# A change to a kernel

A Trainium2 kernel in raw Bass. Each change is traced through the code before it is run; then its result is given, and at the end why.

## The inputs

From the reference program:

~~~python
kernel_name = 'mk_gnn_preln_d2_gnn_r8_a18b32'
~~~

The reference program's inputs, by name, type and shape:

~~~text
x: float32 [6250, 64]
src: int32 [200000]
dst: int32 [200000]
edge_attr_16: float32 [200000, 16]
L0_gnn_msg_w: float32 [3, 144, 64]
L0_gnn_msg_b: float32 [3, 64]
L0_gnn_upd_w: float32 [3, 128, 64]
L0_gnn_upd_b: float32 [3, 64]
L1_gnn_W1: float32 [64, 128]
L1_gnn_b1: float32 [128]
L1_gnn_W2: float32 [128, 64]
L1_gnn_b2: float32 [64]
L1_gnn_t: float32 [1]
~~~

## The kernel

This version passes the check below. Parts that the changes do not touch are left out, as marked.

~~~python
from contextlib import ExitStack
import concourse.bass as bass
from concourse import mybir
P = 128
N = 6250
D = 64
ED = 16
E = 200000
LAYERS = 3
H1 = 128
NT = -(-N // P)
NP = NT * P
K = 4
UE = P * K
TURNS = -(-E // (2 * UE * 4))
UNITS = 4 * TURNS
HALF = UNITS * UE
EP = 2 * HALF
ROW = 256
ROWS = EP // ROW
KEEP_W = EP // P
GROUPS = [(c, min(4, NT - c)) for c in range(0, NT, 4)]
NG = len(GROUPS)
START_ROWS = EP + NP
ZW = START_ROWS * D // P // 64
EPS_LN = 1e-5
EPS_MSG = 1e-7
FAR = 1.0e38
WEIGHTS_CLEAR = 5
CREDIT = 4
F32 = mybir.dt.float32
I32 = mybir.dt.int32
U8 = mybir.dt.uint8
ALU = mybir.AluOpType
ACT = mybir.ActivationFunctionType
AX = mybir.AxisListType
assert START_ROWS * D == P * 64 * ZW and ZW <= 2 * 2 * K * 2 * D
def done(w):
    return w + 1 + CREDIT
def freed(w, slots):
    return w - slots + 1 + CREDIT
def build(nc, x, src, dst, dst_before, dst_last, attr, msg_w, msg_b, upd_w, upd_b, w1, b1, w2, b2, t, out):
    with ExitStack() as ctx:
        def sb(name, shape, dt=F32):
            return ctx.enter_context(nc.sbuf_tensor(name, shape, dt))
        def ps(name):
            return [ctx.enter_context(nc.psum_tensor(f"{name}{i}", [P, 512], F32)) for i in range(2)]
        def sem(name):
            return ctx.enter_context(nc.semaphore(name))
        table = nc.dram_tensor("table", (NP, D), F32).ap()
        start_rows = nc.dram_tensor("start_rows", (START_ROWS, D), F32).ap()
        sums = nc.dram_tensor("sums", (EP, D), F32).ap()
        numden = nc.dram_tensor("numden", (EP, 2 * D), F32).ap()
        maxima = nc.dram_tensor("maxima", (2 * D, HALF), F32).ap()
        keep_d = nc.dram_tensor("keep_d", (EP,), U8).ap()
        bounds_d = nc.dram_tensor("bounds_d", (NP + 1,), F32).ap()
        keep = sb("keep", [P, HALF], U8)
        nodes = sb("nodes", [P, NT, 2 * D])
        big = sb("big", [P, NT * 2 * D])
        ab = big[:, :].rearrange("p (c f) -> p c f", c=NT)
        res = sb("res", [P, NT, D])
        G = sb("G", [P, 4, K, 2, D])
        V = sb("V", [P, 2, K, 2, D])
# ... lines 64 to 69 left out
        idx = sb("idx", [P, 4, 2 * K], I32)
        wtab = sb("wtab", [D, 3 * D])
        wc = sb("wc", [2 * ED, 2 * D])
        wu = sb("wu", [2 * D, D])
        mb_all = sb("mb_all", [P, 2 * D])
        ub_col = sb("ub_col", [D, 1])
        w1_sb = sb("w1_sb", [D, H1])
# ... lines 77 to 82 left out
        def row_wide(tile):
            return tile[:, :, :].rearrange("p r e -> p (r e)")[:, 0:ROWS]
# ... lines 85 to 89 left out
        before = sb("before", [P, NT])
# ... lines 91 to 102 left out
        mean = sb("mean", [P, NT])
        var = sb("var", [P, NT])
        std = sb("std", [P, NT])
        zero_col = sb("zero_col", [1, 1])
        psN, psB, psV, psS = ps("psN"), ps("psB"), ps("psV"), ps("psS")
        HB = NT * D
        def run_max(r, a, b):
            return big[:, r * HB + a:r * HB + b]
        def logit(r):
            return big[:, r * HB + 520:r * HB + 520 + UE]
        def expo(r):
            return big[:, r * HB + 1040:r * HB + 1040 + 2 * UE]
        def weighted(r):
            return big[:, r * HB + 2064:r * HB + 2064 + UE]
        psM = psB + psN
        def update_columns(g):
            return V[:, g % 2].rearrange("p k h f -> p (k h f)")
        def table_columns(g):
            return afill[:, g % 2, :]
        def table_bank(g, c):
            return (psS, psV)[c // 2][g % 2]
        def after(i, j):
            return (i, j + 1) if j < 3 else (i + 1, 0)
        def ahead(i, j):
            return (i, j - 1) if j > 0 else (i - 1, 3)
        x_loaded = sem("x_loaded")
        dst_loaded = sem("dst_loaded")
        last_loaded = sem("last_loaded")
        zero_ready = sem("zero_ready")
        cleared = sem("cleared")
        consts_ready = sem("consts_ready")
        ids_ready = sem("ids_ready")
        v_step = sem("v_step")
        rows_found = sem("rows_found")
        row_got = [sem(f"row_got{i}") for i in range(4)]
        row_counted = sem("row_counted")
        upto_ready = sem("upto_ready")
        bounds_stored = sem("bounds_stored")
        bounds_loaded = sem("bounds_loaded")
        seam_parts = sem("seam_parts")
        seam_reduced = sem("seam_reduced")
        index_ready = sem("index_ready")
        keep_ready = sem("keep_ready")
        keep_stored = sem("keep_stored")
        keep_loaded = sem("keep_loaded")
        var_ready = sem("var_ready")
        std_ready = sem("std_ready")
        h_ready = sem("h_ready")
        table_weights_in = sem("table_weights_in")
        edge_weights_in = sem("edge_weights_in")
        upd_weights_in = sem("upd_weights_in")
        mlp_loaded = sem("mlp_loaded")
        tab_turned = sem("tab_turned")
        tab_copied = sem("tab_copied")
        tab_mult = sem("tab_mult")
        ab_ready = sem("ab_ready")
        table_stored = sem("table_stored")
        scattered = sem("scattered")
        seam_got = sem("seam_got")
# ... lines 162 to 176 left out
        so_ready = sem("so_ready")
        s_stored = [sem(f"s_stored{j}") for j in range(2)]
        reset = sem("reset")
        agg_got = [sem(f"agg_got{g}") for g in range(NG)]
# ... lines 181 to 185 left out
        upd_copied = sem("upd_copied")
        upd_mult = sem("upd_mult")
        x_kept = sem("x_kept")
        identity_copied = sem("identity_copied")
        msg_ready = sem("msg_ready")
        logit_ready = sem("logit_ready")
        pen_ready = sem("pen_ready")
        carry_ready = sem("carry_ready")
        max_ready = sem("max_ready")
        fall_ready = sem("fall_ready")
        ln_step = sem("ln_step")
        diff_ready = sem("diff_ready")
        exp_ready = sem("exp_ready")
        weighted_ready = sem("weighted_ready")
        den_ready = sem("den_ready")
        max_stored = [sem(f"max_stored{j}") for j in range(2)]
        seam_parts_in = sem("seam_parts_in")
        seam_joined = sem("seam_joined")
        seam_patched = sem("seam_patched")
        res_ready = sem("res_ready")
        seam_diff = sem("seam_diff")
        seam_exp = sem("seam_exp")
        fin_turned = sem("fin_turned")
        fin_copied = sem("fin_copied")
        fin_hidden = sem("fin_hidden")
        fin_relu = sem("fin_relu")
        fin_mult = sem("fin_mult")
        fin_done = sem("fin_done")
        out_stored = sem("out_stored")
        src_u = src.rearrange("(u p k) -> u p k", p=P, k=2 * K)
        attr_u = attr.rearrange("c (u e) -> u c e", e=UE)
        start_u = start_rows[0:EP, :].rearrange("(h u p k) f -> h u p k f", h=2, p=P, k=K)
        sums_u = sums.rearrange("(h u p k) f -> h u p (k f)", h=2, p=P, k=K)
        numden_u = numden.rearrange("(h u p k) f -> h u p (k f)", h=2, p=P, k=K)
        max_u = maxima.rearrange("f (u e) -> u f e", e=UE)
        clear_v = start_rows.rearrange("(p r) f -> p (r f)", p=P).rearrange("p (a z) -> p a z", z=ZW)
        x_v = x.rearrange("(p c) f -> p c f", p=P)
        out_v = out.rearrange("(p c) f -> p c f", p=P)
        table_v = table.rearrange("(p c) f -> p c f", p=P)
        def by_k(tile, k):
            return tile.rearrange("c (p k) -> c k p", k=K)[:, k, :]
        block = ctx.enter_context(nc.Block())
        @block.sync
        def _(sp):
            sp.dma_start(big[:, 0:KEEP_W].bitcast(I32), dst.rearrange("(p e) -> p e", p=P)).then_inc(dst_loaded, 16)
            sp.dma_start(big[:, 2048:2048 + KEEP_W].bitcast(I32), dst_before.rearrange("(p e) -> p e", p=P)).then_inc(dst_loaded, 16)
            sp.dma_start(row_wide(pre).bitcast(I32), dst_last.partition_broadcast(P)).then_inc(last_loaded, 16)
            sp.dma_start(res[:, :, :], x_v).then_inc(x_loaded, 16)
            sp.dma_start(w1_sb[:, :], w1).then_inc(mlp_loaded, 16)
            sp.dma_start(w2_sb[:, :], w2).then_inc(mlp_loaded, 16)
            sp.dma_start(b1_col[:, :], b1.rearrange("(p a) -> p a", a=1)).then_inc(mlp_loaded, 16)
            sp.dma_start(b2_row[:, :], b2.rearrange("(a n) -> a n", a=1)).then_inc(mlp_loaded, 16)
            sp.dma_start(t_col[:, :], t.partition_broadcast(P)).then_inc(mlp_loaded, 16)
            sp.wait_ge(keep_ready, 1)
            sp.dma_start(keep_d.rearrange("(p e) -> p e", p=P), big[:, 4096:4096 + KEEP_W // 4].bitcast(U8)).then_inc(keep_stored, 16)
            sp.wait_ge(keep_stored, 16)
            for h in range(2):
                for q in range(4):
                    a, w = q * (HALF // 4), HALF // 4
                    sp.dma_start(keep[D * h:D * h + D, a:a + w],
                                 keep_d[h * HALF + a:h * HALF + a + w].partition_broadcast(D)).then_inc(keep_loaded, 16)
            sp.wait_ge(v_step, 1)
            sp.dma_start(bounds_d[0:1].rearrange("(a b) -> a b", a=1), zero_col[:, :]).then_inc(bounds_stored, 16)
            sp.wait_ge(upto_ready, 1)
            sp.dma_start(bounds_d[1:NP + 1].rearrange("(p c) -> p c", p=P), upto[:, :]).then_inc(bounds_stored, 16)
            sp.wait_ge(bounds_stored, 32)
            sp.dma_start(before[:, :], bounds_d[0:NP].rearrange("(p c) -> p c", p=P)).then_inc(bounds_loaded, 16)
            def load_idx(w, i, j):
                sp.wait_ge(b_ready, freed(w, 4))
                sp.dma_start(idx[:, j, :], src_u[i * 4 + j]).then_inc(idx_ready[j], 16)
            def table_weights(l):
                sp.dma_start(wtab[:, 0:D], msg_w[l, 0:D, :]).then_inc(table_weights_in, 16)
                sp.dma_start(wtab[:, D:2 * D], msg_w[l, D:2 * D, :]).then_inc(table_weights_in, 16)
                sp.dma_start(mb_all[:, 0:D], msg_b[bass.ds(l, 1), :].broadcast_to([P, D])).then_inc(table_weights_in, 16)
            def round_edges(l):
                sp.wait_ge(tab_mult, l * NG + NG)
                sp.dma_start(wc[0:ED, 0:D], msg_w[l, 2 * D:2 * D + ED, :]).then_inc(edge_weights_in, 16)
                sp.dma_start(wc[ED:2 * ED, D:2 * D], msg_w[l, 2 * D:2 * D + ED, :]).then_inc(edge_weights_in, 16)
                sp.dma_start(wu[:, :], upd_w[l, :, :]).then_inc(upd_weights_in, 16)
                sp.dma_start(ub_col[:, :], upd_b[bass.ds(l, 1), :].rearrange("a f -> f a")).then_inc(upd_weights_in, 16)
                for g, (c0, n) in enumerate(GROUPS):
                    sp.wait_ge(ab_ready, l * NG + g + 1)
                    sp.dma_start(table_v[:, c0:c0 + n, :], ab[:, c0:c0 + n, D:2 * D]).then_inc(table_stored, 16)
                if not isinstance(l, int):
                    table_weights(l + 1)
                sp.wait_ge(seam_got, l * 16 + 16)
                sp.dma_start(start_rows[HALF:HALF + 1, :], seam_row[0:1, :]).then_inc(seam_stored, 16)
                with sp.Fori(0, TURNS) as i:
                    for j in range(4):
                        w = (l * TURNS + i) * 4 + j
                        load_idx(w, i, j)
                        sp.wait_ge(b_ready, freed(w, 2))
                        sp.dma_start(At[:, j % 2, :], attr_u[i * 4 + j]).then_inc(attr_ready[j % 2], 16)
                        sp.wait_ge(seam_stored, l * 16 + 16)
                        sp.wait_ge(v_turned, freed(w, 2))
                        for h in range(2):
                            sp.dma_start(V[:, j % 2, :, h, :], start_u[h, i * 4 + j]).then_inc(v_ready[j % 2], 16)
                for r in range(2):
                    sp.wait_ge(s_stored[r], l * (64 * TURNS) + (64 * TURNS + 32))
                sp.dma_start(seam_sum[:, :], sums[HALF - 1, :].partition_broadcast(P)).then_inc(seam_loaded, 16)
            sp.wait_ge(v_step, WEIGHTS_CLEAR)
            table_weights(0)
            with sp.Fori(0, LAYERS - 1) as l:
                round_edges(l)
            round_edges(LAYERS - 1)
            for g, (c0, n) in enumerate(GROUPS):
                sp.wait_ge(msg_ready, g + 1)
                sp.dma_start(table_v[:, c0:c0 + n, :], ab[:, c0:c0 + n, 0:D]).then_inc(table_stored, 16)
            with sp.Fori(0, TURNS) as i:
                for j in range(4):
                    load_idx((i + LAYERS * TURNS) * 4 + j, i, j)
            W = (LAYERS + 1) * UNITS
            for r in range(2):
                sp.wait_ge(s_stored[r], 32 * (1 + W // 2))
                sp.wait_ge(max_stored[r], 16 * (1 + UNITS // 2))
            column = sp.value_load(seam_i[0:1, 1:2], min_val=0, max_val=HALF - 1)
            last_row = numden[HALF:EP, :][bass.ds(column, 1), :].rearrange("a (q f) -> a q f", q=2)
            sp.dma_start(seam_part0, numden[HALF - 1:HALF, :].rearrange("a (q f) -> a q f", q=2)).then_inc(seam_parts_in, 16)
            sp.dma_start(seam_part1, last_row).then_inc(seam_parts_in, 16)
            sp.dma_start(seam_max[:, 0, :], maxima[0:D, HALF - 1:HALF].rearrange("f a -> a f"),
                         allow_slow_non_contiguous=True).then_inc(seam_parts_in, 16)
            sp.dma_start(seam_max[:, 1, :], maxima[D:2 * D, bass.ds(column, 1)].rearrange("f a -> a f"),
                         allow_slow_non_contiguous=True).then_inc(seam_parts_in, 16)
            sp.wait_ge(seam_joined, 1)
            sp.dma_start(last_row, seam_part1).then_inc(seam_patched, 16)
            for g, (c, n) in enumerate(GROUPS):
                sp.wait_ge(fin_done, g + 1)
                sp.dma_start(out_v[:, c:c + n, :], res[:, c:c + n, :]).then_inc(out_stored, 16)
            sp.wait_ge(out_stored, 16 * NG)
        @block.gpsimd
        def _(pool):
            pool.iota(node_i[:, :], pattern=[[1, NT]], base=0, channel_multiplier=NT).then_inc(ids_ready, 1)
            pool.memset(ident[:, :], 0.0).then_inc(ids_ready, 1)
            pool.wait_ge(ids_ready, 2)
            pool.affine_select(out=ident[:, :], in_=ident[:, :], compare_op=ALU.not_equal, fill=1.0, base=0,
                               pattern=[[-1, P]], channel_multiplier=1).then_inc(consts_ready, 1)
            pool.wait_ge(rows_found, 1)
            dst_rows = dst.rearrange("(a b) -> a b", b=ROW)
            for c in range(NT):
                if c >= 4:
                    pool.wait_ge(row_counted, c - 3)
                pool.indirect_dma_start(
                    out=G[:, c % 4].rearrange("p k h f -> p (k h f)")[:, 0:ROW].bitcast(I32), out_offset=None, in_=dst_rows,
                    in_offset=bass.IndirectOffsetOnAxis(ap=row_i[:, c:c + 1], axis=0)).then_inc(row_got[c % 4], 16)
            pool.wait_ge(seam_parts, 1)
            pool.partition_all_reduce(seam_all[:, :], seam_part[:, :], P, bass.bass_isa.ReduceOp.add).then_inc(seam_reduced, 1)
            pool.wait_ge(index_ready, 2)
            pool.wait_ge(cleared, 16 * 2)
            for r in range(2):
                pool.wait_ge(max_stored[r], 16)
                pool.wait_ge(s_stored[r], 32)
            def fetch(w, j):
                pool.wait_ge(idx_ready[j], (w - j) * 4 + 16)
                pool.sem_inc(pool_turn, 1)
                for k in range(K):
                    for h in range(2):
                        pool.indirect_dma_start(
                            out=G[:, j, k, h, :], out_offset=None, in_=table,
                            in_offset=bass.IndirectOffsetOnAxis(ap=idx[:, j, 2 * k + h:2 * k + h + 1], axis=0))\
                            .then_inc(gathered[j], 16)
            def round_edges(l):
                for g, (c0, n) in enumerate(GROUPS):
                    pool.wait_ge(ab_ready, l * NG + g + 1)
                    pool.sem_inc(pool_turn, 1)
                    for c in range(c0, c0 + n):
                        pool.indirect_dma_start(
                            out=start_rows, out_offset=bass.IndirectOffsetOnAxis(ap=start_i[:, c:c + 1], axis=0),
                            in_=ab[:, c, 0:D], in_offset=None).then_inc(scattered, 16)
                pool.wait_ge(scattered, l * (16 * NT) + 16 * NT)
                pool.sem_inc(pool_turn, 1)
                pool.indirect_dma_start(
                    out=seam_row[:, :], out_offset=None, in_=start_rows,
                    in_offset=bass.IndirectOffsetOnAxis(ap=seam_i[:, 0:1], axis=0)).then_inc(seam_got, 16)
                pool.wait_ge(table_stored, l * (16 * NG) + 16 * NG)
                pool.sem_inc(pool_turn, 1)
                with pool.Fori(0, TURNS) as i:
                    for j in range(4):
                        fetch((l * TURNS + i) * 4 + j, j)
                for r in range(2):
                    pool.wait_ge(s_stored[r], l * (64 * TURNS) + (64 * TURNS + 32))
                pool.sem_inc(pool_turn, 1)
                for g, (c0, n) in enumerate(GROUPS):
                    for c in range(c0, c0 + n):
                        pool.indirect_dma_start(
                            out=nodes[:, c, D:2 * D], out_offset=None, in_=sums,
                            in_offset=bass.IndirectOffsetOnAxis(ap=end_i[:, c:c + 1], axis=0)).then_inc(agg_got[g], 16)
            with pool.Fori(0, LAYERS - 1) as l:
                round_edges(l)
            round_edges(LAYERS - 1)
            pool.wait_ge(table_stored, 16 * NG * (LAYERS + 1))
            with pool.Fori(0, TURNS) as i:
                for j in range(4):
                    fetch((i + LAYERS * TURNS) * 4 + j, j)
            W = (LAYERS + 1) * UNITS
            for r in range(2):
                pool.wait_ge(s_stored[r], 32 * (1 + W // 2))
                pool.wait_ge(max_stored[r], 16 * (1 + UNITS // 2))
            pool.wait_ge(seam_patched, 16)
            for g, (c0, n) in enumerate(GROUPS):
                for c in range(c0, c0 + n):
                    pool.indirect_dma_start(
                        out=ab[:, c, :], out_offset=None, in_=numden,
                        in_offset=bass.IndirectOffsetOnAxis(ap=end_i[:, c:c + 1], axis=0)).then_inc(agg_got[g], 16)
        @block.scalar
        def _(act):
            act.wait_ge(zero_ready, 1)
            act.wait_ge(last_loaded, 16)
            act.wait_ge(dst_loaded, 32)
            act.wait_ge(x_loaded, 16)
            zeros = So[:, :, :].rearrange("p r f -> p (r f)")[:, 0:ZW].unsqueeze(1)
            for q in range(8):
                s = s_stored[q % 2] if q < 4 else max_stored[q % 2] if q < 6 else cleared
                act.dma_start(clear_v[:, 8 * q:8 * q + 8, :], zeros.broadcast_to([P, 8, ZW])).then_inc(s, 16)
            for s in (m_ready, so_ready, logit_ready, pen_ready, exp_ready):
                act.sem_inc(s, CREDIT)
            act.wait_ge(var_ready, 1)
            nc.scalar.activation(std[:, :], var[:, :], ACT.Sqrt).then_inc(std_ready, 1)
            def columns(turned, copied, bank, tile, base, g, used=None):
                n = GROUPS[g][1]
                rows = D if tile is table_columns else P
                act.wait_ge(turned, base + g + 1)
                if g >= 2:
                    act.wait_ge(used, base + g - 1)
                nc.scalar.activation(tile(g)[0:rows, 0:n * P], bank[g % 2][0:rows, 0:n * P], ACT.Copy).then_inc(copied, 1)
            def store_slot(w, j):
                act.wait_ge(s_stored[j % 2], (w - j) * 16 + 32 * (j // 2) + 32)
            for g in range(NG):
                columns(tab_turned, tab_copied, psN, table_columns, 0, g, tab_mult)
            def round_edges(l):
                with act.Fori(0, TURNS) as i:
                    for j in range(4):
                        w, r = (l * TURNS + i) * 4 + j, j % 2
                        act.wait_ge(pre_ready, done(w))
                        act.wait_ge(s_ready, freed(w, 2))
                        nc.scalar.activation(m[:, r, :], pre[:, r, :], ACT.Relu).then_inc(m_ready, 1)
                        act.wait_ge(s_turned, done(w))
                        store_slot(w, j)
                        rows = So[:, r, 0:2 * K * D].rearrange("p (h k f) -> p k h f", h=2, k=K)
                        nc.scalar.activation(rows, psS[r][:, :].rearrange("p (k h f) -> p k h f", k=K, h=2),
                                             ACT.Copy).then_inc(so_ready, 1)
                        act.wait_ge(so_ready, done(w))
                        for h in range(2):
                            act.dma_start(sums_u[h, i * 4 + j], So[:, r, h * K * D:(h + 1) * K * D]).then_inc(s_stored[r], 16)
            def update_and_table(l, g):
                n = GROUPS[g][1]
                act.wait_ge(upd_mult, l * NG + g + 1)
                if g >= 2:
                    act.wait_ge(tab_mult, l * NG + (NG + g - 1))
                nc.scalar.activation(table_columns(g)[0:D, 0:n * P], psB[g % 2][0:D, 0:n * P], ACT.Relu,
                                     bias=ub_col[:, 0:1]).then_inc(tab_copied, 1)
            def keep_rows(l, g):
                c0, n = GROUPS[g]
                act.wait_ge(ab_ready, l * NG + (NG + g + 1))
                for a in range(0, n, 2):
                    b = min(2, n - a)
                    ins = nc.scalar.activation(
                        nodes[:, c0 + a:c0 + a + b, 0:D],
                        table_bank(g, a)[:, 0:3 * D * b].rearrange("p (c f) -> p c f", c=b)[:, :, 2 * D:3 * D], ACT.Copy)
                ins.then_inc(x_kept, 1)
            with act.Fori(0, LAYERS - 1) as l:
                round_edges(l)
                for s in range(NG + 2):
                    if s < NG:
                        columns(upd_turned, upd_copied, psN, update_columns, l * NG, s, upd_mult)
                    if 1 <= s < NG + 1:
                        update_and_table(l, s - 1)
# ... lines 452 to 454 left out
            for s in range(NG + 2):
                if s < NG:
                    columns(upd_turned, upd_copied, psN, update_columns, (LAYERS - 1) * NG, s, upd_mult)
                if 1 <= s < NG + 1:
                    update_and_table(LAYERS - 1, s - 1)
                if s >= 2:
                    c0, n = GROUPS[s - 2]
                    act.wait_ge(var_ready, s)
                    nc.scalar.activation(std[:, c0:c0 + n], var[:, c0:c0 + n], ACT.Sqrt).then_inc(std_ready, 1)
            act.wait_ge(mlp_loaded, 80)
            def front(i, j):
                v, r = i * 4 + j, j % 2
                act.wait_ge(b_ready, done(v + LAYERS * UNITS))
                act.wait_ge(diff_ready, freed(v, 2))
                nc.scalar.activation(logit(r), psM[j][:, :], ACT.Copy, scale=t_col[:, 0:1]).then_inc(logit_ready, 1)
                nc.scalar.activation(pre[:, r, :], keep[:, bass.ds(v * UE, UE)], ACT.Copy,
                                     scale=FAR, bias=-FAR).then_inc(pen_ready, 1)
            def middle(i, j):
                v, r = i * 4 + j, j % 2
                act.wait_ge(diff_ready, done(v))
                nc.scalar.activation(expo(r), expo(r), ACT.Exp).then_inc(exp_ready, 1)
                act.wait_ge(max_ready, done(v))
                act.dma_start(max_u[v], run_max(r, 1, UE + 1)).then_inc(max_stored[r], 16)
            def back(i, j):
                v, r = i * 4 + j, j % 2
                w = v + LAYERS * UNITS
                act.wait_ge(s_turned, done(w))
                store_slot(w, j)
                rows = So[:, r, :].rearrange("p (h k q f) -> p q k h f", h=2, k=K, q=2)
                for q, bank in ((0, psS[r]), (1, psV[r])):
                    ins = nc.scalar.activation(rows[:, q], bank[:, :].rearrange("p (k h f) -> p k h f", k=K, h=2), ACT.Copy)
                ins.then_inc(so_ready, 1)
                act.wait_ge(so_ready, done(w))
                for h in range(2):
                    act.dma_start(numden_u[h, v], So[:, r, h * K * 2 * D:(h + 1) * K * 2 * D]).then_inc(s_stored[r], 16)
            def turn(i, first=False, last=False):
                for j in range(4):
                    if not (last and j == 3):
                        front(*after(i, j))
                    middle(i, j)
                    if not (first and j == 0):
                        back(*ahead(i, j))
            front(0, 0)
            turn(0, first=True)
            with act.Fori(1, TURNS - 1) as i:
                turn(i)
# ... lines 501 to 504 left out
            for g, (c0, n) in enumerate(GROUPS):
                columns(fin_turned, fin_copied, psN, update_columns, 0, g, fin_hidden)
                act.wait_ge(fin_hidden, g + 1)
                if g >= 2:
# ... lines 509 to 512 left out
        def _(pe):
# ... lines 514 to 516 left out
            def turn_nodes(turned, copied, bank, base, g):
                c0, n = GROUPS[g]
                if g >= 2:
                    pe.wait_ge(copied, base + g - 1)
                for c in range(n):
                    ins = pe.transpose(bank[g % 2][:, c * P:(c + 1) * P], nodes[:, c0 + c, :], ident[:, :])
                ins.then_inc(turned, 1)
            def make_table(base, g, last=False):
                pe.wait_ge(tab_copied, base + g + 1)
                if last:
                    if g >= 2:
# ... lines 528 to 532 left out
                for c in range(GROUPS[g][1]):
                    x_t = table_columns(g)[0:D, c * P:(c + 1) * P]
                    if last:
                        ins = pe.matmul(psS[g % 2][:, c * D:(c + 1) * D], x_t, ident[0:D, 0:D], start=True, stop=True)
                    else:
                        ins = pe.matmul(table_bank(g, c)[:, c % 2 * 3 * D:(c % 2 + 1) * 3 * D], x_t, wtab[:, :],
                                        start=True, stop=True)
                ins.then_inc(tab_mult, 1)
            def update(l, g):
                n = GROUPS[g][1]
                pe.wait_ge(upd_copied, l * NG + g + 1)
                if g >= 2:
                    pe.wait_ge(tab_copied, l * NG + (NG + g - 1))
                pe.matmul(psB[g % 2][0:D, 0:n * P], wu[:, :], update_columns(g)[:, 0:n * P], start=True, stop=True)\
                    .then_inc(upd_mult, 1)
            pe.wait_ge(h_ready, 1)
            pe.wait_ge(v_step, WEIGHTS_CLEAR)
            pe.wait_ge(table_weights_in, 48)
            pe.wait_ge(identity_copied, 1)
            for s in range(NG + 1):
                if s < NG:
                    turn_nodes(tab_turned, tab_copied, psN, 0, s)
                if s >= 1:
                    make_table(0, s - 1)
            def round_edges(l):
                pe.wait_ge(edge_weights_in, l * 32 + 32)
                pe.wait_ge(ab_ready, l * NG + NG)
                pe.sem_inc(pe_turn, 1)
                with pe.Fori(0, TURNS) as i:
                    for j in range(4):
                        w, r = (l * TURNS + i) * 4 + j, j % 2
                        pe.wait_ge(v_ready[r], (w - j) * 16 + 32 * (j // 2) + 32)
                        pe.wait_ge(filled, freed(w, 2))
                        for k in range(K):
                            ins = pe.transpose(by_k(psV[r][:, :], k), V[:, r, k].rearrange("p h f -> p (h f)"), ident[:, :])
                        ins.then_inc(v_turned, 1)
                        pe.wait_ge(attr_ready[r], (w - j) * 8 + 16 * (j // 2) + 16)
                        pe.wait_ge(pre_ready, freed(w, 2))
                        pe.matmul(psB[r][:, :], wc[:, :], At[:, r, :], start=True, stop=False)
                        pe.wait_ge(gathered[j], (w - j) * 32 + 128)
                        for k in range(K):
                            ins = pe.matmul(by_k(psB[r][:, :], k), G[:, j, k].rearrange("p h f -> p (h f)"), ident[:, :],
                                            start=False, stop=(k == K - 1))
                        ins.then_inc(b_ready, 1)
                        pe.wait_ge(s_ready, done(w))
                        pe.wait_ge(so_ready, freed(w, 2))
                        for k in range(K):
                            ins = pe.transpose(psS[r][:, k * P:(k + 1) * P], by_k(sT[:, r, :], k), ident[:, :])
                        ins.then_inc(s_turned, 1)
            with pe.Fori(0, LAYERS - 1) as l:
                round_edges(l)
                for s in range(NG + 2):
                    if s < NG:
                        pe.wait_ge(agg_ready, l * NG + s + 1)
                        turn_nodes(upd_turned, upd_copied, psN, l * NG, s)
                    if s == 1:
                        pe.wait_ge(upd_weights_in, l * 32 + 32)
                        pe.wait_ge(table_weights_in, l * 48 + 96)
                    if 1 <= s < NG + 1:
                        update(l, s - 1)
# ... lines 593 to 598 left out
            for s in range(NG + 2):
                if s < NG:
                    pe.wait_ge(agg_ready, (LAYERS - 1) * NG + s + 1)
                    turn_nodes(upd_turned, upd_copied, psN, (LAYERS - 1) * NG, s)
                if 1 <= s < NG + 1:
                    update(LAYERS - 1, s - 1)
# ... lines 605 to 607 left out
            def front(i, j):
                v = i * 4 + j
                pe.wait_ge(gathered[j], i * 128 + (LAYERS * TURNS * 128 + 128))
                pe.wait_ge(weighted_ready, freed(v, 4))
                pe.wait_ge(logit_ready, freed(v, 4))
                for k in range(K):
                    ins = pe.transpose(by_k(psM[j][:, :], k), G[:, j, k].rearrange("p h f -> p (h f)"), ident[:, :])
                ins.then_inc(b_ready, 1)
            def back(i, j):
                w, r = i * 4 + j + LAYERS * UNITS, j % 2
                pe.wait_ge(s_ready, done(w))
                pe.wait_ge(so_ready, freed(w, 2))
                for tile, bank in ((sT, psS[r]), (afill, psV[r])):
                    for k in range(K):
                        ins = pe.transpose(bank[:, k * P:(k + 1) * P], by_k(tile[:, r, :], k), ident[:, :])
                ins.then_inc(s_turned, 1)
            def turn(i, last=False):
                for j in range(4):
                    if not (last and j >= 2):
                        front(*after(*after(i, j)))
                    back(i, j)
# ... lines 629 to 634 left out
            for g, (c0, n) in enumerate(GROUPS):
                if g == 0:
                    pe.wait_ge(agg_ready, LAYERS * NG + 1)
                    turn_nodes(fin_turned, fin_copied, psN, 0, 0)
                if g + 1 < NG:
                    pe.wait_ge(agg_ready, LAYERS * NG + g + 2)
                    turn_nodes(fin_turned, fin_copied, psN, 0, g + 1)
                pe.wait_ge(fin_copied, g + 1)
                if g >= 2:
# ... lines 644 to 655 left out
        def _(dve):
            steps = [0]
            def step(ins):
                steps[0] += 1
                ins.then_inc(v_step, 1)
                dve.wait_ge(v_step, steps[0])
            step(nc.vector.memset(zero_col[:, :], 0.0))
            step(nc.vector.memset(ones[:, :], 1.0))
            step(nc.vector.memset(sT[:, :, :], 1.0))
            step(nc.vector.memset(mb_all[:, :], 0.0))
            step(nc.vector.memset(wc[:, :], 0.0))
            nc.vector.memset(So[:, :, :], 0.0).then_inc(zero_ready, 1)
# ... lines 668 to 682 left out
            def layer_norm(last):
                def wide(a):
                    return a[:, :].unsqueeze(2).broadcast_to([P, NT, D])
                lo, hi = nodes[:, :, 0:D], nodes[:, :, D:2 * D]
                step(nc.vector.tensor_reduce(mean[:, :], res[:, :, :], AX.X, ALU.add))
                step(nc.vector.tensor_scalar(mean[:, :], mean[:, :], 1.0 / D, None, ALU.mult))
                step(nc.vector.tensor_tensor(lo, res[:, :, :], wide(mean), ALU.subtract))
                step(nc.vector.tensor_tensor(hi, lo, lo, ALU.mult))
                step(nc.vector.tensor_reduce(var[:, :], hi, AX.X, ALU.add))
                nc.vector.tensor_scalar(var[:, :], var[:, :], 1.0 / D, EPS_LN, ALU.mult, ALU.add).then_inc(var_ready, 1)
                dve.wait_ge(std_ready, last)
                step(nc.vector.reciprocal(std[:, :], std[:, :]))
                step(nc.vector.tensor_tensor(lo, lo, wide(std), ALU.mult))
                return nc.vector.tensor_scalar(lo, lo, 0.0, None, ALU.max)
            dve.wait_ge(consts_ready, 1)
            nc.vector.tensor_copy(wtab[:, 2 * D:3 * D], ident[0:D, 0:D]).then_inc(identity_copied, 1)
            dve.wait_ge(x_loaded, 16)
            layer_norm(1).then_inc(h_ready, 1)
# ... lines 701 to 721 left out
            nc.vector.tensor_copy(start_i[:, :], tmp[:, :]).then_inc(index_ready, 1)
            step(ts(mean[:, :], before[:, :], float(HALF), None, ALU.is_lt))
            step(ts(tmp[:, :], upto[:, :], float(HALF), None, ALU.is_gt))
            step(tt(cross[:, :], mean[:, :], tmp[:, :], ALU.mult))
            step(nc.vector.scalar_tensor_tensor(out=tmp[:, :], in0=before[:, :], scalar=-float(HALF), in1=cross[:, :],
                                                op0=ALU.add, op1=ALU.mult, accum_out=seam_part[:, 0:1]))
            step(nc.vector.scalar_tensor_tensor(out=tmp[:, :], in0=upto[:, :], scalar=-float(HALF + 1), in1=cross[:, :],
                                                op0=ALU.add, op1=ALU.mult, accum_out=seam_part[:, 1:2]))
            step(nc.vector.tensor_reduce(seam_part[:, 2:3], cross[:, :], AX.X, ALU.add))
            dve.sem_inc(seam_parts, 1)
            dve.wait_ge(seam_reduced, 1)
            step(ts(seam_all[:, 0:1], seam_all[:, 0:1], float(HALF), None, ALU.add))
            nc.vector.tensor_copy(seam_i[:, :], seam_all[:, :]).then_inc(index_ready, 1)
            def tiles(a, c0, n):
                return a[:, c0:c0 + n].unsqueeze(2).broadcast_to([P, n, D])
            def copy_table(base, g):
                c0, n = GROUPS[g]
                dve.wait_ge(tab_mult, base + g + 1)
                for a in range(0, n, 2):
                    b = min(2, n - a)
                    ins = tt(ab[:, c0 + a:c0 + a + b, :],
                             table_bank(g, a)[:, 0:3 * D * b].rearrange("p (c f) -> p c f", c=b)[:, :, 0:2 * D],
                             mb_all[:, :].unsqueeze(1).broadcast_to([P, b, 2 * D]), ALU.add)
                ins.then_inc(ab_ready, 1)
            def round_edges(l):
                nc.vector.memset(afill[:, 1, UE - 1:UE], 0.0).then_inc(reset, 1)
                nc.vector.memset(sT[:, 1, UE - 1:UE], 0.0).then_inc(reset, 1)
                dve.wait_ge(keep_loaded, 128)
                dve.wait_ge(reset, l * 2 + 2)
                dve.sem_inc(dve_turn, 1)
                with dve.Fori(0, TURNS) as i:
                    for j in range(4):
                        w, r = (l * TURNS + i) * 4 + j, j % 2
                        kept = keep[:, bass.ds((i * 4 + j) * UE, UE)]
                        dve.wait_ge(v_turned, done(w))
                        nc.vector.tensor_tensor_scan(afill[:, r, :], kept, psV[r][:, :], afill[:, 1 - r, UE - 1:UE],
                                                     ALU.mult, ALU.add).then_inc(filled, 1)
                        dve.wait_ge(filled, done(w))
                        dve.wait_ge(b_ready, done(w))
                        nc.vector.tensor_tensor(pre[:, r, :], afill[:, r, :], psB[r][:, :], ALU.add).then_inc(pre_ready, 1)
                        dve.wait_ge(m_ready, done(w))
                        dve.wait_ge(s_turned, freed(w, 2))
                        nc.vector.tensor_tensor_scan(sT[:, r, :], kept, m[:, r, :], sT[:, 1 - r, UE - 1:UE],
                                                     ALU.mult, ALU.add).then_inc(s_ready, 1)
                        dve.wait_ge(s_ready, done(w))
                dve.wait_ge(seam_loaded, l * 16 + 16)
                nc.vector.tensor_tensor(ab[:, :, 0:D], tiles(cross, 0, NT),
                                        seam_sum[:, :].unsqueeze(1).broadcast_to([P, NT, D]), ALU.mult).then_inc(seam_spread, 1)
                dve.wait_ge(seam_spread, l + 1)
            def take_sums(l, g):
                c0, n = GROUPS[g]
                agg = nodes[:, c0:c0 + n, D:2 * D]
                dve.wait_ge(agg_got[g], l * (16 * n) + 16 * n)
                tt(agg, agg, tiles(has, c0, n), ALU.mult).then_inc(masked, 1)
                dve.wait_ge(masked, l * NG + g + 1)
                tt(agg, agg, ab[:, c0:c0 + n, 0:D], ALU.add).then_inc(agg_ready, 1)
# ... lines 778 to 788 left out
            def norm_start(g):
                c0, n = GROUPS[g]
                rg, lo, hi = res[:, c0:c0 + n, :], nodes[:, c0:c0 + n, 0:D], nodes[:, c0:c0 + n, D:2 * D]
                mg, vg = mean[:, c0:c0 + n], var[:, c0:c0 + n]
                dve.wait_ge(tab_mult, LAYERS * NG + g + 1)
                tt(rg, rg, psS[g % 2][:, 0:n * D].rearrange("p (c f) -> p c f", c=n), ALU.add).then_inc(res_ready, 1)
                dve.wait_ge(res_ready, g + 1)
# ... lines 796 to 799 left out
                step(nc.vector.tensor_reduce(vg, hi, AX.X, ALU.add))
                ts(vg, vg, 1.0 / D, EPS_LN, ALU.mult, ALU.add).then_inc(var_ready, 1)
            def norm_end(g):
                c0, n = GROUPS[g]
                lo = nodes[:, c0:c0 + n, 0:D]
                dve.wait_ge(std_ready, g + 2)
                step(nc.vector.reciprocal(std[:, c0:c0 + n], std[:, c0:c0 + n]))
                step(tt(lo, lo, tiles(std, c0, n), ALU.mult))
                ts(ab[:, c0:c0 + n, 0:D], lo, 0.0, EPS_MSG, ALU.max, ALU.add).then_inc(msg_ready, 1)
                dve.wait_ge(msg_ready, g + 1)
                step(ts(lo, lo, 0.0, None, ALU.max))
# ... lines 811 to 822 left out
            def front(i, j):
                v, r = i * 4 + j, j % 2
                dve.wait_ge(max_stored[r], i * 32 + 16 * (j // 2) + 16)
                nc.vector.tensor_copy(run_max(r, 0, 1), run_max(1 - r, UE, UE + 1)).then_inc(carry_ready, 1)
                dve.wait_ge(carry_ready, done(v))
# ... lines 828 to 849 left out
            def turn(i, last=False):
                for j in range(4):
                    if not (last and j == 3):
                        front(*after(i, j))
                    back(i, j)
# ... lines 855 to 861 left out
            step(tt(top, seam_max[:, 0:1, :], seam_max[:, 1:2, :], ALU.max))
            tt(seam_max, seam_max, top.broadcast_to([1, 2, D]), ALU.subtract).then_inc(seam_diff, 1)
            dve.wait_ge(seam_exp, 1)
            step(ts(seam_f[:, 1, :], seam_f[:, 1, :], -1.0, flag, ALU.add, ALU.mult))
            step(ts(seam_f[:, 1, :], seam_f[:, 1, :], 1.0, None, ALU.add))
            step(ts(seam_f[:, 0, :], seam_f[:, 0, :], flag, None, ALU.mult))
            step(tt(seam_part0, seam_part0, seam_f[:, 0:1, :].broadcast_to([1, 2, D]), ALU.mult))
            step(tt(seam_part1, seam_part1, seam_f[:, 1:2, :].broadcast_to([1, 2, D]), ALU.mult))
            tt(seam_part1, seam_part1, seam_part0, ALU.add).then_inc(seam_joined, 1)
            for g, (c0, n) in enumerate(GROUPS):
# ... lines 872 to 886 left out
def kernel(**inputs):
    import numpy as np
    import concourse.bacc as bacc
    from concourse.bass_utils import run_bass_kernel_spmd
    src = np.zeros((EP,), np.int32)
    src[:E] = inputs["src"]
    src = np.ascontiguousarray(src.reshape(2, UNITS, P, K).transpose(1, 2, 3, 0)).reshape(-1)
    dst = np.full((EP,), N, np.int32)
    dst[:E] = inputs["dst"]
    attr = np.zeros((EP, ED), np.float32)
    attr[:E] = inputs["edge_attr_16"]
    attr = np.ascontiguousarray(attr.reshape(2, HALF, ED).transpose(0, 2, 1)).reshape(2 * ED, HALF)
    x = np.zeros((NP, D), np.float32)
    x[:N] = inputs["x"]
    arrays = {
        "x": x, "src": src, "dst": dst, "dst_before": np.concatenate([np.full((1,), -1, np.int32), dst[:-1]]), "dst_last": dst[ROW - 1::ROW], "attr": attr,
        "msg_w": inputs["L0_gnn_msg_w"], "msg_b": inputs["L0_gnn_msg_b"],
        "upd_w": inputs["L0_gnn_upd_w"], "upd_b": inputs["L0_gnn_upd_b"],
        "w1": inputs["L1_gnn_W1"], "b1": inputs["L1_gnn_b1"], "w2": inputs["L1_gnn_W2"],
# ... lines 906 to 909 left out
    args = [nc.dram_tensor(k, a.shape, mybir.dt.from_np(a.dtype), kind="ExternalInput").ap() for k, a in arrays.items()]
    out = nc.dram_tensor("out", (NP, D), F32, kind="ExternalOutput").ap()
# ... lines 912 to 915 left out
~~~

## The check

Each version is built for the chip and then run in the instruction-level simulator with its race detector on. The run must end, and the outputs must be finite and agree with the reference within bounds. A version can fail by a data race, a semaphore race, a deadlock, NaN or inf, wrong values, a read of memory that it has not written, or a refusal by the build. The simulator fills memory that was never written with NaN and refuses most reads of bytes that still belong to an earlier tile.

## Change 1, to the kernel above

~~~diff
--- before.py
+++ after.py
@@ -23,6 +23,7 @@
 NG = len(GROUPS)
 START_ROWS = EP + NP
 ZW = START_ROWS * D // P // 64
+CLEARS = 32
 EPS_LN = 1e-5
 EPS_MSG = 1e-7
 FAR = 1.0e38
@@ -129,7 +130,7 @@
         dst_loaded = sem("dst_loaded")
         last_loaded = sem("last_loaded")
         zero_ready = sem("zero_ready")
-        cleared = sem("cleared")
+        cleared = [sem(f"cleared{q}") for q in range(3)]
         consts_ready = sem("consts_ready")
         ids_ready = sem("ids_ready")
         v_step = sem("v_step")
@@ -212,6 +213,10 @@
         fin_mult = sem("fin_mult")
         fin_done = sem("fin_done")
         out_stored = sem("out_stored")
+        clear_marks = []
+        for q in range(CLEARS):
+            s = s_stored[q % 2] if q < 4 else max_stored[q % 2] if q < 6 else cleared[q % 3]
+            clear_marks.append((s, 16 * (1 + sum(s is a for a, _ in clear_marks))))
         src_u = src.rearrange("(u p k) -> u p k", p=P, k=2 * K)
         attr_u = attr.rearrange("c (u e) -> u c e", e=UE)
         start_u = start_rows[0:EP, :].rearrange("(h u p k) f -> h u p k f", h=2, p=P, k=K)
@@ -224,9 +229,16 @@
         table_v = table.rearrange("(p c) f -> p c f", p=P)
         def by_k(tile, k):
             return tile.rearrange("c (p k) -> c k p", k=K)[:, k, :]
+        def all_cleared(eng):
+            for s, value in clear_marks[2:6] + clear_marks[-3:]:
+                eng.wait_ge(s, value)
         block = ctx.enter_context(nc.Block())
         @block.sync
         def _(sp):
+            def table_weights(l):
+                sp.dma_start(wtab[:, 0:D], msg_w[l, 0:D, :]).then_inc(table_weights_in, 16)
+                sp.dma_start(wtab[:, D:2 * D], msg_w[l, D:2 * D, :]).then_inc(table_weights_in, 16)
+                sp.dma_start(mb_all[:, 0:D], msg_b[bass.ds(l, 1), :].broadcast_to([P, D])).then_inc(table_weights_in, 16)
             sp.dma_start(big[:, 0:KEEP_W].bitcast(I32), dst.rearrange("(p e) -> p e", p=P)).then_inc(dst_loaded, 16)
             sp.dma_start(big[:, 2048:2048 + KEEP_W].bitcast(I32), dst_before.rearrange("(p e) -> p e", p=P)).then_inc(dst_loaded, 16)
             sp.dma_start(row_wide(pre).bitcast(I32), dst_last.partition_broadcast(P)).then_inc(last_loaded, 16)
@@ -236,14 +248,11 @@
             sp.dma_start(b1_col[:, :], b1.rearrange("(p a) -> p a", a=1)).then_inc(mlp_loaded, 16)
             sp.dma_start(b2_row[:, :], b2.rearrange("(a n) -> a n", a=1)).then_inc(mlp_loaded, 16)
             sp.dma_start(t_col[:, :], t.partition_broadcast(P)).then_inc(mlp_loaded, 16)
+            sp.wait_ge(v_step, WEIGHTS_CLEAR)
+            table_weights(0)
             sp.wait_ge(keep_ready, 1)
             sp.dma_start(keep_d.rearrange("(p e) -> p e", p=P), big[:, 4096:4096 + KEEP_W // 4].bitcast(U8)).then_inc(keep_stored, 16)
             sp.wait_ge(keep_stored, 16)
-            for h in range(2):
-                for q in range(4):
-                    a, w = q * (HALF // 4), HALF // 4
-                    sp.dma_start(keep[D * h:D * h + D, a:a + w],
-                                 keep_d[h * HALF + a:h * HALF + a + w].partition_broadcast(D)).then_inc(keep_loaded, 16)
             sp.wait_ge(v_step, 1)
             sp.dma_start(bounds_d[0:1].rearrange("(a b) -> a b", a=1), zero_col[:, :]).then_inc(bounds_stored, 16)
             sp.wait_ge(upto_ready, 1)
@@ -253,10 +262,6 @@
             def load_idx(w, i, j):
                 sp.wait_ge(b_ready, freed(w, 4))
                 sp.dma_start(idx[:, j, :], src_u[i * 4 + j]).then_inc(idx_ready[j], 16)
-            def table_weights(l):
-                sp.dma_start(wtab[:, 0:D], msg_w[l, 0:D, :]).then_inc(table_weights_in, 16)
-                sp.dma_start(wtab[:, D:2 * D], msg_w[l, D:2 * D, :]).then_inc(table_weights_in, 16)
-                sp.dma_start(mb_all[:, 0:D], msg_b[bass.ds(l, 1), :].broadcast_to([P, D])).then_inc(table_weights_in, 16)
             def round_edges(l):
                 sp.wait_ge(tab_mult, l * NG + NG)
                 sp.dma_start(wc[0:ED, 0:D], msg_w[l, 2 * D:2 * D + ED, :]).then_inc(edge_weights_in, 16)
@@ -283,8 +288,12 @@
                 for r in range(2):
                     sp.wait_ge(s_stored[r], l * (64 * TURNS) + (64 * TURNS + 32))
                 sp.dma_start(seam_sum[:, :], sums[HALF - 1, :].partition_broadcast(P)).then_inc(seam_loaded, 16)
-            sp.wait_ge(v_step, WEIGHTS_CLEAR)
-            table_weights(0)
+            all_cleared(sp)
+            for h in range(2):
+                for q in range(4):
+                    a, w = q * (HALF // 4), HALF // 4
+                    sp.dma_start(keep[D * h:D * h + D, a:a + w],
+                                 keep_d[h * HALF + a:h * HALF + a + w].partition_broadcast(D)).then_inc(keep_loaded, 16)
             with sp.Fori(0, LAYERS - 1) as l:
                 round_edges(l)
             round_edges(LAYERS - 1)
@@ -330,10 +339,7 @@
             pool.wait_ge(seam_parts, 1)
             pool.partition_all_reduce(seam_all[:, :], seam_part[:, :], P, bass.bass_isa.ReduceOp.add).then_inc(seam_reduced, 1)
             pool.wait_ge(index_ready, 2)
-            pool.wait_ge(cleared, 16 * 2)
-            for r in range(2):
-                pool.wait_ge(max_stored[r], 16)
-                pool.wait_ge(s_stored[r], 32)
+            all_cleared(pool)
             def fetch(w, j):
                 pool.wait_ge(idx_ready[j], (w - j) * 4 + 16)
                 pool.sem_inc(pool_turn, 1)
@@ -393,13 +399,8 @@
             act.wait_ge(dst_loaded, 32)
             act.wait_ge(x_loaded, 16)
             zeros = So[:, :, :].rearrange("p r f -> p (r f)")[:, 0:ZW].unsqueeze(1)
-            for q in range(8):
-                s = s_stored[q % 2] if q < 4 else max_stored[q % 2] if q < 6 else cleared
-                act.dma_start(clear_v[:, 8 * q:8 * q + 8, :], zeros.broadcast_to([P, 8, ZW])).then_inc(s, 16)
             for s in (m_ready, so_ready, logit_ready, pen_ready, exp_ready):
                 act.sem_inc(s, CREDIT)
-            act.wait_ge(var_ready, 1)
-            nc.scalar.activation(std[:, :], var[:, :], ACT.Sqrt).then_inc(std_ready, 1)
             def columns(turned, copied, bank, tile, base, g, used=None):
                 n = GROUPS[g][1]
                 rows = D if tile is table_columns else P
@@ -409,8 +410,15 @@
                 nc.scalar.activation(tile(g)[0:rows, 0:n * P], bank[g % 2][0:rows, 0:n * P], ACT.Copy).then_inc(copied, 1)
             def store_slot(w, j):
                 act.wait_ge(s_stored[j % 2], (w - j) * 16 + 32 * (j // 2) + 32)
-            for g in range(NG):
-                columns(tab_turned, tab_copied, psN, table_columns, 0, g, tab_mult)
+            for q in range(CLEARS):
+                if q >= 3:
+                    act.wait_ge(*clear_marks[q - 3])
+                act.dma_start(clear_v[:, 2 * q:2 * q + 2, :], zeros.broadcast_to([P, 2, ZW])).then_inc(clear_marks[q][0], 16)
+                if q == CLEARS - NG - 1:
+                    act.wait_ge(var_ready, 1)
+                    nc.scalar.activation(std[:, :], var[:, :], ACT.Sqrt).then_inc(std_ready, 1)
+                if q >= CLEARS - NG:
+                    columns(tab_turned, tab_copied, psN, table_columns, 0, q - (CLEARS - NG), tab_mult)
             def round_edges(l):
                 with act.Fori(0, TURNS) as i:
                     for j in range(4):
~~~

### Trace

1. The diff, hunk by hunk.
- `CLEARS = 32` is new.
- `cleared` becomes three semaphores.
- `clear_marks` lists (semaphore, value) for 32 clears over `s_stored`, `max_stored` and `cleared`.
- `all_cleared(eng)` waits for seven of the marks.
- SP: `table_weights(0)` moves ahead of `wait_ge(keep_ready, 1)`. The eight `keep` loads move behind `all_cleared(sp)`, just before the layers.
- Pool: five waits on clears become `all_cleared(pool)`.
- ACT: eight clears of 8 chunks become 32 clears of 2 chunks, each from the fourth on behind a wait for the clear three earlier. The first `Sqrt` and the 13 `columns` calls are placed inside that loop.

2. Sizes. NT = 49, TURNS = 49, UNITS = 196, HALF = 100352, EP = 200704, NP = 6272, START_ROWS = 206976, ZW = 1617, NG = 13. The clears cover `2 * q:2 * q + 2` for q = 0..31, so chunks 0..63 of `clear_v`, each once. The source `So` has 2048 columns against 1617 read. Coverage is complete and in bounds.

3. The marks by hand.
- q0 gives (s_stored0, 16), q1 (s_stored1, 16), q2 (s_stored0, 32), q3 (s_stored1, 32).
- q4 gives (max_stored0, 16), q5 (max_stored1, 16).
- From q6, `cleared[q % 3]`: q6, q9, ..., q30 on cleared0 end at 144; q7, ..., q31 on cleared1 end at 144; q8, ..., q29 on cleared2 end at 128.

`clear_marks[2:6] + clear_marks[-3:]` is s_stored0 at 32, s_stored1 at 32, both max_stored at 16, cleared2 at 128, cleared0 at 144 and cleared1 at 144. These are the full totals, so `all_cleared` covers every clear. The later constants `+ 32` on `s_stored` and `16 *(1 + ...)` on `max_stored` still match, since two and one clears per semaphore remain.

4. SP's moved weights. Does `table_weights(0)` overwrite something still being cleared? `wait_ge(v_step, WEIGHTS_CLEAR)` needs five steps; the DVE steps are `zero_col`, `ones`, `sT`, `mb_all`, `wc`, so the `mb_all` memset is finished. `wtab[:, 2 * D:3 * D]` is disjoint from the loaded columns.

5. A lost order from the same move. Formerly the weights went out after `wait_ge(keep_stored, 16)`, which ordered PE's table, and so DVE's writes of `ab`, after the DMA that reads `big[:, 4096:4488]`. `ab` is `big`, and column 4096 belongs to c = 32, written in `copy_table` at g = 8. Can that write now overtake the store? DVE reads `before` in `step(ts(mean[:, :], before[:, :], ...))` ahead of the table copies. `before` is loaded by SP after `wait_ge(keep_stored, 16)` and `wait_ge(bounds_stored, 32)`. The DVE wait on `bounds_loaded` would lie in left-out lines 701-721, unchanged by the diff; with it the order holds by another path.

6. The moved `keep` loads. They read `keep_d` after `wait_ge(keep_stored, 16)` on the same queue's sequencer. DVE still takes `wait_ge(keep_loaded, 128)` = 8 x 16 before the scan. Nothing printed before that reads `keep`.

7. Deadlock question. ACT issues q18, then waits `var_ready`; DVE's `layer_norm(1)` needs `x_loaded`, not a clear. Then q19..q31 alternate with `columns` g = 0..12. Column g needs `tab_turned` and, from g = 2, `tab_mult`, which PE gives from `table_weights_in` (now early) and, in partly unseen `make_table`, bank releases by DVE. DVE reaches `copy_table` after `seam_reduced`; Pool makes that reduction before `all_cleared(pool)`, and SP loads `before` ahead of `all_cleared(sp)`. So neither block on `all_cleared` starves ACT's loop, and q31 is issued. No cycle appears in the printed lines.

8. `So` reuse. Clears read `So` until the last one lands; ACT's first `So` write waits `s_turned`, hence PE's `v_ready`, hence SP's V load, which follows `all_cleared(sp)`. `seam_row` writes and Pool scatters into `start_rows` also follow `all_cleared`. These accesses are ordered.

9. The new throttle waits, first trips. The lines are:
`if q >= 3: act.wait_ge(*clear_marks[q - 3])` then `act.dma_start(...).then_inc(clear_marks[q][0], 16)`.
- q0 is issued on s_stored0, q1 on s_stored1, q2 on s_stored0, with no wait between them.
- At q3 ACT waits s_stored0 >= 16. Two DMAs, q0 and q2, are in flight on that semaphore, 32 increments in all.

Can the value 16 be reached by something other than q0's completion? The Trainium skill (DMA: Bandwidth & Descriptors) states that each DMA raises its semaphore by single steps from engines that finish independently, that completion is not FIFO per issuing engine, and that two DMAs in flight on one semaphore can fill each other's count. So 16 may come from a mixture of q0's and q2's increments. Being issued on the same ACT queue does not close it, and no wait stands between q0 and q2.
- At q4 ACT waits s_stored1 >= 16 while q1 and q3 may both be in flight: q3 was released by s_stored0, which says nothing of q1. The same ambiguity.

10. The rest of the loop. q5 waits s_stored0 >= 32, the sum of both DMAs, unambiguous. q6 waits s_stored1 >= 32, likewise. q7 and q8 wait max_stored at 16, one DMA each. From q9 the wait is on the very semaphore about to be incremented, cleared0 >= 16 with only q6 issued there; at the last trip q31 waits cleared1 >= 128 with eight DMAs issued. Three semaphores match a window of three; the two `s_stored` semaphores in the first four trips do not. The old code waited only for the total 32 there.

11. Weighing. Data stay correct, since the early waits only throttle and `all_cleared` waits totals; wrong values and deadlock are not expected. The ambiguous wait at q3 is built into the program and comes on every schedule, near the start of ACT's stream. A detector of waits that different increments can meet should report s_stored0 >= 16. The residual doubt is the unseen DVE wait of step 5 and whether the check credits an order to DMAs of one queue. The forecast is a semaphore race.

Verdict before the run: it fails with a semaphore race (chance of passing: 10 in 100).

### Result

The version failed with a semaphore race.

~~~text
SemaphoreRace: Activation (I-2069) waits for semaphore $163 s_stored0 >= 16, which can be met by Activation (I-2065) (incremented it to 16) and also by Activation (I-2067) (incremented it to 32): on hardware the wait may pass after either.
~~~

## Trying a fix

Step 9 found it. The waiter is the throttle at q = 3; I-2065 is q0, reaching 16, and I-2067 is q2, reaching 32, both on `s_stored0`. Its q4 case on `s_stored1` needs the same repair: clears sharing a semaphore must lie three trips apart, totals kept.

~~~diff
--- before.py
+++ after.py
@@ -216,5 +216,5 @@
         clear_marks = []
         for q in range(CLEARS):
-            s = s_stored[q % 2] if q < 4 else max_stored[q % 2] if q < 6 else cleared[q % 3]
+            s = max_stored[q // 3] if q in (2, 5) else s_stored[q % 3] if q < 6 else cleared[q % 3]
             clear_marks.append((s, 16 * (1 + sum(s is a for a, _ in clear_marks))))
         src_u = src.rearrange("(u p k) -> u p k", p=P, k=2 * K)
~~~

The first six clears now use s_stored0, s_stored1, max_stored0, s_stored0, s_stored1, max_stored1. Each reuse comes after the throttle's wait for the earlier use, so that wait has one possible source. The totals stay 32 and 16, and `clear_marks[2:6]` still holds all four. The risk is a second fault hidden so far: the earlier weights let `columns` write `afill` sooner, and the setup code left out might still use it. A pass is likely. Chance of passing: 84 in 100.

The patched version passed the check.

The run confirms that the patched version passes as a whole, though it was not run on a chip. The `s_stored1` half and the moves of the weights and the `keep` loads were not tested alone. The patch cures the ambiguous waits and gives up nothing of the change: the window of three and all 32 clears remain. The forecast's remark on `afill` guessed at left-out setup code; the run reported no fault there.

## Why change 1 failed

The rule that decides the case is that a wait must not be one that an increment it does not count can help to meet. Such an increment is safe when it is ordered after the wait, or after the increments that the wait counts; that of q2 is ordered after neither. It comes from the message, and the Trainium skill's DMA page that step 9 names gives the ground. Before the change, no printed wait asked for 16 on `s_stored`: the Pool waited for the total of 32.

On a chip the wait really can pass early, but by the printed code it only throttles: destinations are disjoint, and consumers wait for full totals through `all_cleared`. So only the checker objects (not run on a chip).

The trace in hindsight. Steps 9 and 10 decide the case and hold. The case of q4 in step 9 follows by the same arithmetic, though the message does not name it; the patched version removes it too. In step 3, `cleared0` and `cleared1` end at 144 and `cleared2` at 128, as recounted. Step 5 rested on a left-out `bounds_loaded` wait and step 7 on partly unseen `make_table`. The patched version keeps both moves and passes, which settles these doubts for the simulator.

To carry over. When a throttle waits on the DMA issued n places earlier, list the semaphore of each trip and check that every later DMA on that semaphore is issued either after the wait or after the DMAs that the wait counts are known to be complete, especially in the first trips where borrowed semaphores repeat at a shorter period.
